# A change to a kernel

A Trainium2 kernel in Tile. Each change is traced through the code before it is run; then its result is given, and at the end why.

## The reference

~~~python
import numpy as np
import jax
import jax.numpy as jnp
def _softmax(x, axis=-1):
    return jax.nn.softmax(x, axis=axis)
def _gelu(x):
    return jax.nn.gelu(x, approximate=True)
def _silu(x):
    return jax.nn.silu(x)
def _sigmoid(x):
    return jax.nn.sigmoid(x)
def _layernorm(x, axis=-1, eps=1e-05):
    m = jnp.mean(x, axis=axis, keepdims=True)
    v = jnp.var(x, axis=axis, keepdims=True)
    return (x - m) / jnp.sqrt(v + eps)
def _scatter_add(tgt, idx, src, axis=0):
    return tgt.at[idx].add(src)
def _segment_sum(src, seg, n):
    return jax.ops.segment_sum(src, seg, n)
kernel_name = 'mk_gnn_preln_d1_gnn_r16_d8cdef'
def setup_inputs(seed: int=0):
    np.random.seed(seed)
    _w = jnp.asarray
    def _rec_inputs():
        import jax
        import jax.numpy as jnp
        _gk = jax.random.key(seed)
        x = -0.0002117 + 1 * jax.random.normal(jax.random.fold_in(_gk, 1), (625, 512), jnp.float32)
        _s = jax.random.randint(jax.random.fold_in(_gk, 2), (10000,), 0, 625, jnp.int32)
        _d = jax.random.randint(jax.random.fold_in(_gk, 3), (10000,), 0, 625, jnp.int32)
        _loop = jnp.arange(625, dtype=jnp.int32)
        src = jnp.concatenate([_s, _d, _loop])
        dst = jnp.concatenate([_d, _s, _loop])
        _o = jnp.argsort(dst, stable=True)
        src = src[_o]
        dst = dst[_o]
        edge_type_4 = jax.random.randint(jax.random.fold_in(_gk, 12), (20625,), 0, 4, jnp.int32)
        edge_weight = jax.random.uniform(jax.random.fold_in(_gk, 13), (20625,), jnp.float32, 0.0, 0.999995)
        return (x, src, dst, edge_type_4, edge_weight)
    x, src, dst, edge_type_4, edge_weight = _rec_inputs()
    def _L0_gnn_setup():
        import jax, jax.numpy as jnp
        import numpy as np
        DIM = 512
        NUM_REL = 4
        N_NODES = 3125
        N_EDGES = 10000
        def _layer_norm(x, g, b, eps=1e-05):
            mu = jnp.mean(x, axis=-1, keepdims=True)
            var = jnp.mean((x - mu) ** 2, axis=-1, keepdims=True)
            return (x - mu) * jax.lax.rsqrt(var + eps) * g + b
        key = jax.random.key(seed)
        ks = jax.random.split(key, 16)
        s = 1.0 / np.sqrt(DIM)
        inp = {'x': jax.random.normal(ks[0], (N_NODES, DIM), jnp.float32), 'edge_index': jax.random.randint(ks[1], (2, N_EDGES), 0, N_NODES, jnp.int32), 'edge_type': jax.random.randint(ks[2], (N_EDGES,), 0, NUM_REL, jnp.int32), 'edge_weight': jax.random.uniform(ks[3], (N_EDGES,), jnp.float32), 'W_self': jax.random.uniform(ks[4], (DIM, DIM), jnp.float32, -s, s), 'b_self': jnp.zeros((DIM,), jnp.float32), 'W_rel': jax.random.uniform(ks[5], (NUM_REL, DIM, DIM), jnp.float32, -s, s), 'b_rel': jnp.zeros((NUM_REL, DIM), jnp.float32), 'ln1_g': jnp.ones((DIM,), jnp.float32), 'ln1_b': jnp.zeros((DIM,), jnp.float32), 'ln2_g': jnp.ones((DIM,), jnp.float32), 'ln2_b': jnp.zeros((DIM,), jnp.float32), 'W_ffn1': jax.random.uniform(ks[6], (DIM, 2 * DIM), jnp.float32, -s, s), 'b_ffn1': jnp.zeros((2 * DIM,), jnp.float32), 'W_ffn2': jax.random.uniform(ks[7], (2 * DIM, DIM), jnp.float32, -1.0 / np.sqrt(2 * DIM), 1.0 / np.sqrt(2 * DIM)), 'b_ffn2': jnp.zeros((DIM,), jnp.float32)}
        return inp
    _L0_gnn_all = _L0_gnn_setup()
    _L0_gnn_in = {k: v for k, v in _L0_gnn_all.items() if k in ('W_self', 'b_self', 'W_rel', 'b_rel', 'ln1_g', 'ln1_b', 'ln2_g', 'ln2_b', 'W_ffn1', 'b_ffn1', 'W_ffn2', 'b_ffn2')}
    del _L0_gnn_all
    return {'x': x, 'src': src, 'dst': dst, 'edge_type_4': edge_type_4, 'edge_weight': edge_weight, 'L0_gnn_W_self': _L0_gnn_in['W_self'], 'L0_gnn_b_self': _L0_gnn_in['b_self'], 'L0_gnn_W_rel': _L0_gnn_in['W_rel'], 'L0_gnn_b_rel': _L0_gnn_in['b_rel'], 'L0_gnn_ln1_g': _L0_gnn_in['ln1_g'], 'L0_gnn_ln1_b': _L0_gnn_in['ln1_b'], 'L0_gnn_ln2_g': _L0_gnn_in['ln2_g'], 'L0_gnn_ln2_b': _L0_gnn_in['ln2_b'], 'L0_gnn_W_ffn1': _L0_gnn_in['W_ffn1'], 'L0_gnn_b_ffn1': _L0_gnn_in['b_ffn1'], 'L0_gnn_W_ffn2': _L0_gnn_in['W_ffn2'], 'L0_gnn_b_ffn2': _L0_gnn_in['b_ffn2']}
def reference(x, src, dst, edge_type_4, edge_weight, L0_gnn_W_self, L0_gnn_b_self, L0_gnn_W_rel, L0_gnn_b_rel, L0_gnn_ln1_g, L0_gnn_ln1_b, L0_gnn_ln2_g, L0_gnn_ln2_b, L0_gnn_W_ffn1, L0_gnn_b_ffn1, L0_gnn_W_ffn2, L0_gnn_b_ffn2):
    import jax
    import jax.numpy as jnp
    def _L0_gnn_ref(x, edge_index, edge_type, edge_weight, W_self, b_self, W_rel, b_rel, ln1_g, ln1_b, ln2_g, ln2_b, W_ffn1, b_ffn1, W_ffn2, b_ffn2):
        import jax, jax.numpy as jnp
        import numpy as np
        DIM = 512
        NUM_REL = 4
        N_NODES = 3125
        N_EDGES = 10000
        def _layer_norm(x, g, b, eps=1e-05):
            mu = jnp.mean(x, axis=-1, keepdims=True)
            var = jnp.mean((x - mu) ** 2, axis=-1, keepdims=True)
            return (x - mu) * jax.lax.rsqrt(var + eps) * g + b
        n = x.shape[0]
        src, dst = (edge_index[0], edge_index[1])
        xs = x[src]
        total_msg = jnp.zeros_like(xs)
        for r in range(NUM_REL):
            w_r = jnp.where(edge_type == r, edge_weight, 0.0)
            total_msg = total_msg + (xs @ W_rel[r] + b_rel[r]) * w_r[:, None]
        agg = jax.ops.segment_sum(total_msg, dst, num_segments=n)
        deg = jax.ops.segment_sum(edge_weight, dst, num_segments=n)
        agg = agg / jnp.maximum(deg, 1.0)[:, None]
        h = x @ W_self + b_self + agg
        x1 = _layer_norm(x + h, ln1_g, ln1_b)
        ffn = jax.nn.gelu(x1 @ W_ffn1 + b_ffn1, approximate=False) @ W_ffn2 + b_ffn2
        out = _layer_norm(x1 + ffn, ln2_g, ln2_b)
        return out
    edge_index = jnp.stack([src, dst])
    h = jnp.maximum(_layernorm(x, axis=-1), 0.0)
    x = x + _L0_gnn_ref(h, edge_index, edge_type_4, edge_weight, L0_gnn_W_self, L0_gnn_b_self, L0_gnn_W_rel, L0_gnn_b_rel, L0_gnn_ln1_g, L0_gnn_ln1_b, L0_gnn_ln2_g, L0_gnn_ln2_b, L0_gnn_W_ffn1, L0_gnn_b_ffn1, L0_gnn_W_ffn2, L0_gnn_b_ffn2)
    return x
_drawn_inputs = setup_inputs
def setup_inputs(seed=0):
    import zlib
    import numpy as np
    out = dict(_drawn_inputs(seed))
    spreads = {'L0_gnn_b_self': (0.0, 0.1),
     'L0_gnn_b_rel': (0.0, 0.1),
     'L0_gnn_ln1_g': (1.0, 0.2),
     'L0_gnn_ln1_b': (0.0, 0.1),
     'L0_gnn_ln2_g': (1.0, 0.2),
     'L0_gnn_ln2_b': (0.0, 0.1),
     'L0_gnn_b_ffn1': (0.0, 0.417),
     'L0_gnn_b_ffn2': (0.0, 0.1)}
    factors = {}
    for name, (base, spread) in spreads.items():
        noise = np.random.default_rng([zlib.crc32(name.encode()), seed]).standard_normal(out[name].shape)
        drawn = base * np.exp(spread * noise) if base else spread * noise
        out[name] = jnp.asarray(drawn.astype(out[name].dtype))
    for name, factor in factors.items():
        out[name] = (out[name] * factor).astype(out[name].dtype)
    return out
~~~

## The kernel

This version passes the check below. Parts that the changes do not touch are left out, as marked.

~~~python
from contextlib import ExitStack
import math
import concourse.bass as bass
import concourse.tile as tile
from concourse import mybir
from concourse.masks import make_identity
from concourse._compat import with_exitstack
F32 = mybir.dt.float32
F32R = mybir.dt.float32r
I32 = mybir.dt.int32
BF16 = mybir.dt.bfloat16
AF = mybir.ActivationFunctionType
ALU = mybir.AluOpType
P = 128
EG = 3
# ... lines 16 to 22 stand in the diff
        def edge_of(node, sign):
            q = min(node, n_nodes) / n_nodes
            return node * per_node + sign * (4.0 * math.sqrt(n_free * q * (1.0 - q)) + 1.0)
        self.window = []
        for j in range(n_tiles):
            lo = max((n for n in range(n_nodes) if edge_of(n, 1) <= j * P), default=0)
# ... lines 29 to 34 left out
        inner = [j for j in range(n_tiles) if set(self.blocks_of(j)) <= set(range(1, nb - 1))]
# ... lines 36 to 50 left out
    def lines(self):
        outer = [(b, [j for j, bs in enumerate(self.blocks) if bs == [b]]) for b in (0, len(self.first) - 1)]
        return [(b, t[0], min(len(t), most)) for (b, t), most in zip(outer, LINES)]
class Plan:
    class Op:
        pass
    BEHIND = 1.0
# ... lines 58 to 60 left out
    def op(self, engine, us, fn, after=(), take=(), give=(), lag=0.08, rank=None, order=False, level=None):
        o = Plan.Op()
        o.engine, o.us, o.fn, o.take, o.give, o.lag, o.rank, o.level = engine, us, fn, list(take), list(give), lag, rank, level
        if engine == "PE":
            o.lag = max(lag, Plan.BEHIND)
            o.us = us * Plan.LONGER
        o.after = [(a, a.us if order and a.engine == engine else a.us + (0.0 if a.engine == engine == "PE" else a.lag))
                   for a in after if a is not None]
        o.n, o.at, o.nexts, o.buffers = len(self.ops), None, [], {}
# ... lines 70 to 82 left out
    def times(self):
# ... lines 84 to 88 left out
        while left:
# ... lines 90 to 102 left out
            for o in can.values():
# ... lines 104 to 106 left out
                for k in o.take:
                    buffers[k] -= 1
                    if k in unused:
                        o.buffers.setdefault(k, []).append(unused[k].pop(0))
                for k in o.give:
                    k, of, at = (k, None, 0) if isinstance(k, str) else (*k, 0)[:3]
                    back.append((t + o.us + o.lag, k, of.buffers[k][at] if of else None))
# ... lines 114 to 123 left out
def gnn_layer(ctx, tc, x, edges, edge_line, edge_groups, w_self, w_rel, w_ffn1, w_ffn2, rows_in, bf1_in, out, n_edges):
    nc = tc.nc
    N, D = out.shape
    R = w_rel.shape[0]
    F = w_ffn1.shape[2]
    NT = edges.shape[2]
    NB = -(-N // P)
    NP = NB * P
    KD = D // P
# ... lines 133 to 136 left out
    NC = R * NB
    HOTS = 4
    OUTER = (0, NB - 1)
# ... lines 140 to 144 left out
    const = ctx.enter_context(tc.tile_pool(name="const", bufs=1))
# ... lines 146 to 150 left out
    ps_add = ctx.enter_context(tc.tile_pool(name="ps_add", bufs=1, space=bass.MemoryType.PSUM))
    mid = ctx.enter_context(tc.tile_pool(name="mid", bufs=1))
    own_buffers = {"ps": [ps.tile([P, D], F32, name=f"ps_{i}") for i in range(4)],
                   "add": [ps_add.tile([P, D], F32, name=f"add_{i}") for i in range(2)]}
# ... lines 155 to 163 left out
    early = early_stack.enter_context(tc.tile_pool(name="early", bufs=1))
    xs = const.tile([P, NB, D], F32, name="xs")
# ... lines 166 to 168 left out
    ws_sb = const.tile([P, KD, D], F32, name="ws_sb")
# ... lines 170 to 190 left out
        at = sum(n * P + 2 * NEAR + 1 for _, _, n in lines[:i])
# ... lines 192 to 227 left out
    bself_bc, g1_bc, b1_bc, g2_bc, b2_bc, bf2_bc = (
        rows[:, i * D:(i + 1) * D] for i in range(6))
    ident = const.tile([P, P], F32, name="ident")
# ... lines 231 to 235 left out
    INNER = NB - len(OUTER)
    xw = const.tile([P, 5, INNER], F32, name="xw")
    x_cols = const.tile([P, INNER, EG, 3], F32, name="x_cols")
    x_on = const.tile([P, INNER, EG - 1], F32, name="x_on")
# ... lines 240 to 247 left out
    before = early.tile([P, P], F32, name="before")
# ... lines 249 to 259 left out
    def aggregate(st, name, scaled=False):
# ... lines 261 to 263 left out
        if scaled:
            nc.vector.tensor_scalar(t[:, 0:1], mv[:, 1:2], EPS, RS ** -2, op0=ALU.add, op1=ALU.mult)
        else:
            nc.vector.tensor_scalar(t[:, 0:1], mv[:, 1:2], EPS, None, op0=ALU.add)
# ... lines 268 to 273 left out
    def turn(in_, name, n=KD):
        p = buffer("ps").rearrange("p (k q) -> p k q", q=P)
        for k in range(n):
            nc.tensor.transpose(p[:, k, :], in_[:, k * P:(k + 1) * P], ident)
# ... lines 278 to 282 left out
    hT = [const.tile([P, KD, P], F32, tag="T", name=f"hT_{b}", bufs=NB) for b in range(NB)]
    rx = const.tile([P, NB, 3], F32, name="rx")
    def pre_norm(i, mean):
        for c in (slice(0, D // 2), slice(D // 2, D)) if i == 0 else (slice(0, D),):
            nc.vector.tensor_scalar(z[:, i, c], xs[:, i, c], mean, 0.0, op0=ALU.subtract, op1=ALU.max)
        nc.vector.tensor_scalar(rx[:, i, 0:1], var_of[i], EPS, None, op0=ALU.add)
        rsqrt_pow(rx[:, i, :])
    var_of = {}
    def x_stats(i):
        st = work.tile([P, 2 if i == 0 else 1, 6], F32, tag="bn", name=f"st_x{i}", bufs=HOTS)
        w = D // st.shape[1]
        for h in range(st.shape[1]):
            nc.vector.bn_stats(st[:, h, :], xs[:, i, h * w:(h + 1) * w])
# ... lines 296 to 301 left out
    LA = 3
    CH = 2
    NL = NC - KEPT
    held = range(NL - LA * CH, NL)
    kept = {}
    stored = []
    def table_rows(r, i, between=None):
        c = r * NB + i
        cuts = (0, 3 * D // 4, D) if c == NC - 1 else (0, D)
        at = [slice(*h) for h in zip(cuts, cuts[1:])]
        p = [buffer("ps") for h in at]
        for p_, h in zip(p, at):
            for k in range(KD):
                if k == KD // 2 and between:
                    between()
                nc.tensor.matmul(p_[:, :h.stop - h.start], hT[i][:, k, :], wr_sb[r][:, k, h],
                                 start=(k == 0), stop=(k == KD - 1))
        if c >= NL:
            m = kept[c] = const.tile([P, D], F32, name=f"m_{c}")
        else:
# ... lines 322 to 324 left out
            m = kept["pair"][:, k, :]
            if c in held:
                kept[OUTER[0], c] = m
        row0 = r * NP + i * P
        for p_, h in zip(p, at):
# ... lines 330 to 335 stand in the diff
            if k0 == 0:
                p.append(buffer("ps"))
            for k in range(k0, k0 + KD // 2):
# ... lines 339 to 346 stand in the diff
    wgt = ed[:, 3, :].bitcast(F32)
    row_i = const.tile([P, NT], I32, name="row_i")
    node_i = early.tile([P, 2, NT], I32, name="node_i")
    shift = early.tile([P, 2, NT], F32, name="shift")
    n_out = const.tile([1, 1], I32, name="n_out")
    lim = early.tile([P, 4, NT], F32, name="lim")
    limits = []
    for j in range(NT):
        b0, b1 = plan[j][0], plan[j][-1]
        limits.append(window(b0, j) if b0 == b1 == OUTER[1] else (b0 * P, (b1 + 1) * P))
# ... lines 357 to 362 left out
    def edge_columns():
        nc.vector.scalar_tensor_tensor(row_i, typ_f, float(NP), src_f, op0=ALU.mult, op1=ALU.add)
# ... lines 365 to 380 left out
    NE = sum(n for _, _, n in banked_blocks)
    GW = D // NC
# ... lines 383 to 394 left out
    key_row = node_row[:, :GW * NC]
    w2 = mid.tile([P, 2, NE], F32R, name="w2")
    def outer_columns():
        ki = key[:, 0:2, :].bitcast(I32)
        nc.vector.tensor_copy(fl, ed[:, 0:3, :])
        nc.vector.tensor_scalar(shift, fl[:, 0:2, :], float(ep.gap_at), float(ep.gap), op0=ALU.is_ge, op1=ALU.mult)
# ... lines 401 to 403 left out
        for b, j0, n in banked_blocks:
            to, at = slice(k, k + n), slice(j0, j0 + n)
# ... lines 406 to 414 left out
        for _, j0, n in banked_blocks:
            to, at = slice(k, k + n), slice(j0, j0 + n)
            nc.vector.scalar_tensor_tensor(key[:, 1, to], typ_f[:, at], float(NB), key[:, 1, to],
                                           op0=ALU.mult, op1=ALU.add)
            k += n
        nc.vector.scalar_tensor_tensor(key[:, 1, :], key[:, 2, :], float(NC), key[:, 1, :],
                                       op0=ALU.mult, op1=ALU.add)
    bank = {}
    def empty_bank(k):
        b, n0, n1 = bank_of[k]
        p, t = bank[b, n0], mid.tile([P, D], F32, tag="sum", name=f"sum_{b}_{n0}", bufs=SUM)
# ... lines 426 to 432 left out
        def added():
            if starts_:
                if both > n0:
                    nc.vector.tensor_add(t[:, :(both - n0) * NC].rearrange("p (n c) -> p n c", c=NC),
# ... lines 437 to 450 left out
    OD_W = max(window(b, j)[1] - window(b, j)[0] for k, (b, j) in enumerate(outer_tiles) if not first_of_bank(k))
    def node_hots(k0, n, box):
# ... lines 453 to 455 left out
        for k in range(k0, k0 + n):
# ... lines 457 to 463 left out
            nc.vector.tensor_scalar(ow[:, :(hi - lo) * NC], key_row[:, :(hi - lo) * NC], key[:, 1, k:k + 1],
                                    None, op0=ALU.is_equal)
            box[k] = ow
    def weighted_hots(k0, n, box):
        box["ohw"] = buffer("ohw")
        for k in range(k0, k0 + n):
            for part in range(2):
                nc.scalar.activation(box["ohw"][:, k - k0, part, :], box["oh"][:, k - k0, :], AF.Copy,
                                     scale=w2[:, part, k:k + 1].bitcast(F32))
    def last_of_bank(k):
        return k + 1 == NE or first_of_bank(k + 1)
    def outer_sum(k, k0, box):
# ... lines 476 to 479 left out
        for part in range(2):
            start = part == 0 and first_of_bank(k)
            end = n1 if start else hi
            nc.tensor.matmul(bank[b, n0][:, (lo - n0) * NC:(end - n0) * NC], box["ohw"][:, k - k0, part, :],
                             box[k][:, :(end - lo) * NC], start=start, stop=(last_of_bank(k) and part == 1))
    far = const.tile([P, 2 * len(lines)], F32, name="far")
    spill, place, found, weight, cell, line_f, line_key = [], [], [], [], [], [], []
    for b, _, n in lines:
        spill.append(early.tile([P, n], F32, name=f"spill_{b}"))
        nc.gpsimd.iota(spill[-1], pattern=[[1, n]], base=P * NC * P, channel_multiplier=n,
                       allow_small_or_imprecise_dtypes=True)
        for of, name in ((place, "place"), (found, "found"), (weight, "weight")):
            of.append(early.tile([P, n], F32, name=f"{name}_{b}"))
# ... lines 493 to 497 left out
    def line_columns(i, e):
        b, _, n = lines[i]
        own = slice(NEAR, NEAR + n)
        up = early.tile([P, 2, n + 2 * NEAR + 1], F32, tag="line_up", name=f"line_up{b}", bufs=1)
        nc.vector.tensor_copy(line_f[i], line[i][:, 0:3, :])
        nc.vector.tensor_scalar(up, line_f[i][:, 0:2, :], float(ep.gap_at), float(ep.gap), op0=ALU.is_ge, op1=ALU.mult)
        nc.vector.tensor_add(line_f[i][:, 0:2, :], line_f[i][:, 0:2, :], up)
        s, d, t = (line_f[i][:, f, :] for f in range(3))
        nc.vector.scalar_tensor_tensor(t, t, float(NP), s, op0=ALU.mult, op1=ALU.add)
        nc.vector.scalar_tensor_tensor(line_key[i], t, 1024.0, d, op0=ALU.mult, op1=ALU.add)
        part = early.tile([P, n], F32, tag="line_s", name=f"line_s{b}", bufs=1)
        at = early.tile([P, n], F32, tag="line_t", name=f"line_t{b}", bufs=1)
# ... lines 510 to 513 left out
        e.tensor_scalar(part, s[:, own], 0.5 - P / 2, 1.0 / P, op0=ALU.add, op1=ALU.mult)
        e.tensor_scalar(part, part, near, None, op0=ALU.add)
        e.tensor_scalar(part, part, -near, None, op0=ALU.add)
        e.tensor_scalar(to, s[:, own], float(NC * P - 1), None, op0=ALU.mult)
        e.tensor_add(to, to, d[:, own])
        e.tensor_add(to, to, t[:, own])
        e.tensor_scalar(part, part, float(P - P * NC * P), float(-b * P), op0=ALU.mult, op1=ALU.add)
        e.tensor_sub(part, part, spill[i])
        e.tensor_add(to, to, part)
    def line_check(i):
# ... lines 524 to 526 left out
        for k, at in enumerate((2 * NEAR + 1, NEAR + 1)):
            nc.vector.scalar_tensor_tensor(junk[:, k, :], d[:, NEAR:NEAR + n], 0.0, d[:, at:at + n], op0=ALU.add,
                                           op1=(ALU.is_equal, ALU.is_gt)[k], accum_out=far[:, 2 * i + k:2 * i + k + 1])
    def line_sums(i, k0, k1):
        n, at, key = k1 - k0, slice(k0, k1), line_key[i]
# ... lines 532 to 535 left out
        nc.vector.reduce_sum(earlier, same[:, :, :NEAR], axis=mybir.AxisListType.X)
        nc.vector.scalar_tensor_tensor(earlier, earlier, 0.0, found[i][:, at], op0=ALU.is_equal, op1=ALU.mult)
        nc.vector.tensor_mul(earlier, earlier, place[i][:, at])
        nc.vector.tensor_add(cell[i][:, at], earlier, spill[i][:, at])
        nc.vector.tensor_tensor(same[:, :, NEAR:], same[:, :, NEAR:],
# ... lines 541 to 552 stand in the diff
        scattered[i].append(s.ins)
    def wait_for(i, others, reason):
        for j in others:
            tc.add_manual_dep(i.ins, j.name, mybir.DependencyInfo(mybir.DependencyClass.Sync, mybir.DependencyReason.DATA),
                              reason=reason)
    def after_stores():
        wait_for(nc.gpsimd.memset(idle[:, :2], 0.0), [*stored[:NC - 1], *sum(scattered, [])], "rows are stored")
    def load_sums(i):
        b = lines[i][0]
        sums_w[b] = const.tile([P, NC, P], F32, name=f"sums_w{b}")
        wait_for(nc.scalar.dma_start(sums_w[b], cells[i][:P * NC * P, :].rearrange("(p c n) o -> p c (n o)", p=P, c=NC)),
                 scattered[i][:-1], "all cells are there")
    rdeg = const.tile([P, NB], F32, name="rdeg")
# ... lines 566 to 572 left out
    deg_at = [(slice(0, GROUP0), slice(0, GROUP0)), (slice(GROUP0, GROUP0 + GROUPS), None),
              (slice(GROUP0 + GROUPS, ND), slice(GROUP0 + EG * GROUPS, NT))]
    def degree_columns():
# ... lines 576 to 584 left out
        for to, of in deg_at:
            if of is None:
# ... lines 587 to 589 left out
            else:
                nc.vector.tensor_copy(rel[:, to], lim[:, 2, of])
                nc.vector.tensor_copy(whole[:, to], wgt[:, of])
# ... lines 593 to 601 left out
    def group_columns():
        first = grouped(dst_f)[:, :, 0:1].to_broadcast([P, GROUPS, EG - 1])
        nc.vector.scalar_tensor_tensor(wgt_g, grouped(dst_f)[:, :, 1:], 0.0, first, op0=ALU.add, op1=ALU.not_equal,
# ... lines 605 to 608 left out
        for b in range(1, NB - 1):
            n = ep.size[b]
            nc.vector.tensor_scalar(xw[:n, 0, b - 1:b], xw[:n, 4, 0:1], float(b * P), None, op0=ALU.add)
# ... lines 612 to 617 left out
    def degree_sums(j0, nj, oc, w3):
        for j in range(j0, j0 + nj):
            s = ep.starts[deg_tiles[j]]
            lo, hi = max(s, 0), min(s + W, NP)
            for q in range(lo // D, (hi - 1) // D + 1):
                a, z_ = max(lo, q * D), min(hi, (q + 1) * D)
                if q not in pdeg:
                    pdeg[q] = buffer("add")
# ... lines 626 to 631 left out
    def first_edges():
# ... lines 633 to 636 left out
        nc.vector.tensor_scalar(x_group, first[:, :INNER], -1.0, 0.0, op0=ALU.add, op1=ALU.max)
# ... lines 638 to 656 left out
        nc.vector.reduce_sum(x_deg, x_on, axis=mybir.AxisListType.X)
        nc.vector.tensor_add(rdeg[:, 1:NB - 1], rdeg[:, 1:NB - 1], x_deg)
        nc.vector.tensor_scalar(rdeg, rdeg, 1.0, None, op0=ALU.max)
# ... lines 660 to 713 left out
    def root_steps(box, first):
        def root():
            nc.scalar.activation(box["t"][:, 1:2], box["t"][:, 0:1], AF.Sqrt)
        def improve():
            v, y, a = (box["t"][:, j:j + 1] for j in range(3))
            nc.vector.reciprocal(y, y)
            nc.vector.scalar_tensor_tensor(a, y, v, y, op0=ALU.mult, op1=ALU.mult)
            nc.vector.scalar_tensor_tensor(y, a, 3.0, y, op0=ALU.subtract, op1=ALU.mult)
        return [("root", "ACT", 0.25, root, [first]), ("r3", "DVE", 0.55, improve, ["root", "a"])]
    def feed_forward(x1T_b, box, members, name, halves=False):
# ... lines 724 to 726 left out
        def up(f):
            pu = pus[f] = buffer("ps")
            for k in range(KD):
                nc.tensor.matmul(pu[:, :nn], w1_sb[:, k, f * P:(f + 1) * P], x1T_b()[:, k, :nn],
                                 start=(k == 0), stop=(k == KD - 1))
        def act(f):
            nc.scalar.activation(box["gT"][:, f, :nn], pus[f][:, :nn], AF.Gelu, bias=bf1[:, f:f + 1])
        def down(i):
            at, zi, xi, store = members[i]
            n = at.stop - at.start
            cols = [slice(*c) for c in zip(cuts, cuts[1:])] if halves else [slice(0, D)]
# ... lines 738 to 758 left out
            def centred():
                got["a"] = buffer("ow")
                nc.vector.scalar_tensor_tensor(got["a"], got["y"], got["mean"], g2_bc,
                                               op0=ALU.subtract, op1=ALU.mult)
            def scaled():
                for c in (slice(0, 5 * D // 8), slice(5 * D // 8, D)) if halves else cols:
                    nc.vector.scalar_tensor_tensor(got["y"][:, c], got["a"][:, c], got["t"][:, 1:2], xi[:, c],
                                                   op0=ALU.mult, op1=ALU.add)
                    store(got["y"], c)
            n_f = 4 if halves else 2
# ... lines 769 to 777 left out
            norm += [] if halves else rsqrt_steps(got, "mean")
            norm.append(("a", "DVE", 0.70, centred, ["mean"]))
            norm += root_steps(got, "mean") if halves else []
# ... lines 781 to 785 left out
        n, at = ep.size[b], ep.first[b]
# ... lines 787 to 791 left out
    MS = 8
    SPINS = 4
    OD = 4
    OD1 = 3
    OH = 3
    SUM = 3
# ... lines 798 to 804 stand in the diff
    GATHER = 1.26
# ... lines 806 to 815 stand in the diff
    later_groups = [(a, min(2, NE - a)) for a in range(0, NE, 2)]
    pieces = [(0, 0, FIRST_PIECE)]
    for i, (_, _, n) in enumerate(lines):
        pieces += [(i, k, min(k + PIECE, n)) for k in range(0 if i else FIRST_PIECE, n, PIECE)]
    columns = []
    own_buffers.update(od1=[mid.tile([P, GW * NC], F32R, name=f"od1_{i}") for i in range(OD1)],
                       od=[mid.tile([P, OD_W * NC], F32R, name=f"od_{i}") for i in range(OD)],
# ... lines 823 to 828 left out
    def next_columns():
        i, k0, k1 = pieces.pop(0)
        line_sums(i, k0, k1)
        columns.extend((i, k) for k in range(k0, k1))
    with tc.manual_schedule(engines={PE, DVE, ACT, mybir.EngineType.Pool}):
# ... lines 834 to 847 left out
        for r in range(R):
            for i in range(NB):
                step = r * NB + i
# ... lines 851 to 853 left out
                while hots and (hots[0][0] + 3 <= step or step == DEGREES_AT):
                    degree_sums(*hots.pop(0)[1])
                if step + 3 < NB:
                    pre_norm(step + 3, x_stats(step + 3))
                if step == LINE_AT:
# ... lines 859 to 865 stand in the diff
                if step == COLUMNS_OF_EDGES_AT:
                    outer_columns()
                    edge_columns()
                if step == COLUMNS_OF_EDGES_AT + 1:
                    group_columns()
# ... lines 871 to 881 stand in the diff
                    for g_bc in (g1_bc, g2_bc):
                        nc.vector.tensor_scalar(g_bc, g_bc, 1.0 / RS, None, op0=ALU.mult)
                if step == DEGREES_AT:
                    spread_rows = degree_end()
                if step == SPREAD_AT:
                    spread_rows()
                    for k in range(len(lines)):
                        line_check(k)
# ... lines 890 to 900 stand in the diff
    of_sum = {}
    for j in range(NT):
        if len(plan[j]) > 1 or plan[j][0] not in OUTER:
            of_sum.setdefault(tuple(plan[j]), []).append(j)
    order_of = sorted(of_sum, key=lambda bs: (not set(bs) & set(OUTER), -bs[0] if set(bs) & set(OUTER) else bs))
    inner = [b for b in range(NB) if b not in OUTER]
    together = [[OUTER[0]], [OUTER[1]]] + [[b] for b in inner]
    G = 4
    own_buffers["ms"] = [edge.tile([P, D], F32, name=f"ms_{i}", bufs=1) for i in range(MS)]
# ... lines 910 to 919 left out
    for n, b in enumerate((OUTER[0], OUTER[1], *inner)):
        first, second, added = self_part(b)
        rank = (2, 0.1 * n) if n < len(OUTER) else (5, n)
        s0 = op("PE", 1.735, first, take=["ps"], rank=rank)
        s = op("PE", 1.735, second, after=[s0], give=["T"], lag=0.25, rank=rank)
        own[b] = op("DVE", 0.68, added, after=[s], give=[("ps", s0)], rank=(0.6,) if b in OUTER else None, level=4.5)
# ... lines 926 to 928 left out
    def gather(j, ms):
        ms[j] = buffer("ms")
        nc.gpsimd.indirect_dma_start(
            out=ms[j], out_offset=None, in_=table[:, :],
            in_offset=bass.IndirectOffsetOnAxis(ap=row_i[:, j:j + 1], axis=0))
    def first_row(j, ms, box):
        box["sum"] = buffer("add")
        nc.scalar.activation(box["sum"], ms[j], AF.Copy, scale=wgt[:, j:j + 1])
    def high(j, box):
        box["high"] = edge.tile([P, D], F32R, tag="es", name=f"eh_{j}", bufs=ES)
        nc.scalar.copy(box["high"], box["sum"])
    def low(j, box):
        box["low"] = edge.tile([P, D], F32R, tag="es", name=f"el_{j}", bufs=ES)
        nc.vector.tensor_sub(box["low"], box["sum"], box["high"].bitcast(F32))
    def parted(k, units):
        return len(units[k]) > 1 and k % PARTED[1] < PARTED[0] and k + 3 < len(units)
    def row_added(j, ms, box, parts):
        k, q = divmod(j - GROUP0, EG)
        to = box["sum"]
        if q == EG - 1 and not parts:
            to = edge.tile([P, D], F32, tag="es", name=f"es_{j}", bufs=ES)
        nc.vector.scalar_tensor_tensor(to, ms[j], wgt_g[:, k, q - 1:q], box["sum"], op0=ALU.mult, op1=ALU.add)
        box["sum"] = to
    def edge_hots(bs, units, ohs):
# ... lines 953 to 957 left out
        else:
            for q, (j_,) in enumerate(units):
                nc.vector.tensor_scalar(ohs[0][:, q, :].bitcast(F32), row, d[:, j_:j_ + 1], wgt[:, j_:j_ + 1],
                                        op0=ALU.is_equal, op1=ALU.mult)
# ... lines 962 to 965 left out
    def edge_sum(bs, k, q, last, ohs, box, j):
        if k == 0:
            acc[bs] = ps_acc.tile([P, D], F32, tag="acc", name=f"acc{bs[0]}_{len(bs)}")
        if "low" in box:
            nc.tensor.matmul(acc[bs], ohs[0][:, q, :], box["high"], start=(k == 0), stop=False)
            nc.tensor.matmul(acc[bs], ohs[0][:, q, :], box["low"], start=False, stop=last)
        else:
# ... lines 973 to 987 stand in the diff
            nc.tensor.matmul(p[:, :D // 2], zeros[:, D // 2:D // 2 + P], zeros[:, D // 2:], start=True, stop=True)
    H = P // 2
    ms = {}
    g_last, g_before, n = absorbed, None, 0
    for bs in order_of:
# ... lines 993 to 1000 left out
        for b in range(1, NB - 1):
            if bs == ((b, b + 1) if b < NB - 2 else (b,)):
                for q in range(EG - 1):
                    g_last = op("POOL", GATHER, lambda b=b, q=q: gather_first(b, q, ms), after=[g_last, first_ready],
                                take=["ms"], lag=LAND, order=True, rank=(0, n))
                    adds[b].append(op("DVE", 0.75, lambda b=b, q=q: add_first(b, q, ms), after=[g_last],
                                      give=[("ms", g_last)], lag=SLACK, rank=(0.3, n), level=0.05))
        for k, unit in enumerate(units):
# ... lines 1009 to 1016 left out
            for j in unit:
                g_before = g_last
                g_last = op("POOL", GATHER, lambda j=j: gather(j, ms), after=[g_last], take=["ms"], lag=LAND, order=True,
# ... lines 1020 to 1023 left out
            for q, (j, g) in enumerate(zip(unit, got)):
# ... lines 1025 to 1027 left out
                elif q == 0:
                    h = row0 = op("ACT", 0.69, lambda j=j, box=box: first_row(j, ms, box), after=[g],
                                  take=["add"], give=[("ms", g)], lag=SLACK, rank=rank)
                else:
                    parts = parted(k, units)
                    h = op("DVE", 0.75, lambda j=j, box=box, parts=parts: row_added(j, ms, box, parts), after=[g, h],
                           take=["es"] if whole and not parts else [],
                           give=[("ms", g)] + ([("add", row0)] if whole and not parts else []), lag=LATER, rank=rank)
                    h_last = h
                    if whole and parts:
                        h = op("ACT", 0.65, lambda j=j, box=box: high(j, box), after=[h], take=["es"], rank=rank)
                        h = op("DVE", 0.7, lambda j=j, box=box: low(j, box), after=[h], take=["es"], give=[("add", row0)], lag=0.6, rank=rank, level=0.7)
            end = unit is units[-1]
            parts = parted(k, units)
            m = op("PE", 0.47 if parts else 0.87,
                   lambda bs=bs, k=k, q=k - k0, end=end, ohs=ohs, box=box, j=unit[0]: edge_sum(bs, k, q, end, ohs, box, j),
                   after=[h, hots_op, m], take=["acc"] if k == 0 else [],
                   give=([("ms", got[0])] if len(unit) == 1 else ["es"] * (1 + parts)) + (["oh"] if unit is some[-1] else []), lag=0.25, rank=rank, level=0.25)
# ... lines 1046 to 1048 left out
        for q, b in enumerate(bs):
            half_ = slice(0, P) if len(bs) == 1 else slice(H, P) if q == 0 else slice(0, H)
# ... lines 1051 to 1053 left out
    def chunk_load(b, c, n):
        t = const.tile([P, CH, D], F32, tag="tr", name=f"tr_{b}_{c}", bufs=LA)
        kept.update({(b, c + k): t[:, k, :] for k in range(n)})
# ... lines 1057 to 1063 left out
    for i, (k0, n_) in enumerate(later_groups):
        box = {}
        rank = (0.55, i)
        big = sum(first_of_bank(k) for k in range(k0, k0 + n_))
# ... lines 1068 to 1077 left out
        for k in range(k0, k0 + n_):
# ... lines 1079 to 1084 left out
            bank_op = before_ if first else bank_op
            if last:
                steps = {}
                e = op("DVE", 0.38, lambda k=k, steps=steps: (steps.update(zip("ac", empty_bank(k))), steps["a"]()),
                       after=[before_, *banked[-1:]], rank=(0.5, i), level=0.25)
# ... lines 1090 to 1096 stand in the diff
            ld = op("SP", 0.3, lambda b=b, c=c, n=n: chunk_load(b, c, n), after=[ld], take=["tr"], lag=6.2, order=True,
                    rank=(0, i))
            here.update({(b, c + k): ld for k in range(n)})
        first, last = m[b] is None, i % NC == NC - 1
        m[b] = op("PE", 0.87, lambda b=b, c=c, first=first, last=last: chunk_sum(b, c, first, last),
                  after=[m[b], here.get((b, c)), *(banked if b == OUTER[1] else [])], take=["one"] if first else [],
                  give=["tr"] if c < NL and (c + NL) % CH == CH - 1 else [], lag=0.25, rank=(2, 2 + 0.01 * i), level=1.5)
        if i == 8:
            t = op("PE", 0.2, lambda: at_.update(copied=total_outside()), after=[m[b], first_ready], take=["ps"], lag=8.0, rank=(2, 2.085))
            t = op("DVE", 0.15, lambda: at_["copied"](), after=[t], give=[("ps", t)], lag=2.0, rank=(0.5,), level=4.5)
        if i == 2 * NC - 4:
            op("PE", 0.1, read_outside, after=[t, m[b]], rank=(2, 2.365))
    for b in OUTER:
        adds[b].append(op("DVE", 0.72, lambda b=b: add_to(b, lambda: acc[b,], slice(0, P)),
# ... lines 1111 to 1114 left out
    def copy_turned(p, b, k0, k1):
        if k0 == 0:
            x1T[b] = const.tile([P, KD, P], F32, tag="T", name=f"x1T_{b}", bufs=NB)
        nc.scalar.copy(x1T[b][:, k0:k1, :], p[k0][:, :k1 - k0, :])
    made_of = {}
    for b in range(NB):
# ... lines 1121 to 1123 left out
        for name, eng, us, fn, needs in steps:
            made[name] = op(eng, us, fn, after=[made[a] for a in needs] if needs else dep + [own[b]],
                            lag=1.0 if name == "x1" and b != inner[-1] else 0.08, take=["ow"] if name in ("a", "x1") else [],
                            give=[("ow", made["a"])] if name == "x1" else [],
                            rank=(0.4,) if b in OUTER and name != "bias" else None)
        p = {}
        parts_ = ((0, KD // 2), (KD // 2, KD)) if b == inner[-1] else ((0, KD),)
        for k0, k1 in parts_:
            t = op("PE", 0.46 / len(parts_), lambda got=got, p=p, b=b, k0=k0, k1=k1: p.update(
# ... lines 1133 to 1141 left out
    for blocks in together:
        members, n = [], 0
        last = blocks == together[-1]
        for b in blocks:
            nb_ = ep.size[b]
            members.append((slice(n, n + nb_), z[:, b, :], xs[:, b, :], lambda o, c, b=b: store_block(b, o, c)))
# ... lines 1148 to 1151 left out
        ups, downs = feed_forward(lambda b=blocks[0]: x1T[b], box, members, blocks[0], halves=last)
        gel = []
        for f, (up, act) in enumerate(ups):
# ... lines 1155 to 1159 left out
        if last:
            turned_g2 = [op("DVE", 0.4, lambda: nc.vector.tensor_scalar(g2_bc, g2_bc, -RS / 2, None, op0=ALU.mult),
                            after=turned_g2),
                         op("ACT", 1.5, lambda: nc.scalar.activation(root_of, ones, AF.Sqrt), after=gel)]
        for i, (parts, norm) in enumerate(downs):
# ... lines 1165 to 1185 left out
    for o in todo.ops:
        for k, n in o.buffers.items() if o.engine == "PRE" else ():
            assert n == [(met[k] + i) % len(own_buffers[k]) for i in range(len(n))]
            met[k] += len(n)
    with tc.If(at_["outside"] > 0):
# ... lines 1191 to 1194 left out
        nc.vector.tensor_scalar(g2_bc, g2_bc, -2 / RS, None, op0=ALU.mult)
        with tc.For_i(0, NT, 1) as j:
# ... lines 1197 to 1206 left out
            nc.vector.tensor_scalar(go, node_row, gw[:, 0:1], gw[:, 1:2],
                                    op0=ALU.is_equal, op1=ALU.mult)
# ... lines 1209 to 1217 left out
        with tc.For_i(0, NB, 1) as b:
            xb = buffer("ms")
# ... lines 1220 to 1222 left out
            mean, rt = aggregate(st, "x_again")
            rsqrt_pow(rt)
            zb = buffer("ms")
            nc.vector.tensor_scalar(zb, xb, mean, 0.0, op0=ALU.subtract, op1=ALU.max)
            nc.vector.tensor_add(xb, xb, b2_bc)
            hT_ = const.tile([P, KD, P], F32, tag="T", name="hT_again", bufs=NB)
            transposed(hT_, zb, "h_again")
# ... lines 1230 to 1237 stand in the diff
            nc.vector.tensor_copy(ext, z[:, bass.ds(b, 1), :].rearrange("p b d -> p (b d)"))
            nc.vector.scalar_tensor_tensor(zb, ext, rd, zb, op0=ALU.mult, op1=ALU.add)
            got = {}
            for _, _, _, step, _ in first_norm(zb, "again", got):
                step()
            x1T_ = const.tile([P, KD, P], F32, tag="T", name="x1T_again", bufs=NB)
            transposed(x1T_, got["x1"], "x1_again")
            box = {"gT": edge.tile([P, KF, P], F32, tag="gT", name="gT_again", bufs=GT)}
            ups, downs = feed_forward(
                lambda: x1T_, box,
                [(slice(0, P), zb, xb, lambda o, c: nc.sync.dma_start(out[bass.ds(b * NG, NG), :], o[:NG]))], "again")
# ... lines 1249 to 1251 left out
            for parts, norm in downs:
                for *_, step in parts:
                    step()
                for _, _, _, step, _ in norm:
                    if step:
                        step()
# ... lines 1258 to 1261 left out
def kernel(**inputs):
# ... lines 1263 to 1270 left out
    def tiled(v, fill):
        v = _np.concatenate([v, _np.full(nt * P - n_edges, fill, v.dtype)])
        v = v.reshape(nt, P).copy()
        at = slice(ep.group0, ep.group0 + EG * ep.groups)
# ... lines 1275 to 1287 left out
    for _, j0, n in ep.lines():
        part = slice(j0 * P, min((j0 + n) * P, n_edges))
# ... lines 1290 to 1303 left out
    for name, v in [("x", x), ("edges", edges), ("edge_line", edge_line), ("edge_groups", edge_groups), *((k, a[k]) for k in _WS), ("rows", rows), ("bf1", bf1)]:
        arrays[f"in_{name}_dram"] = v
        args.append(nc.dram_tensor(f"in_{name}_dram", v.shape, mybir.dt.from_np(v.dtype), kind="ExternalInput").ap())
    for i, (shape, dtype) in enumerate(_OUTS):
        dt = mybir.dt.from_np(_np.dtype(dtype))
        args.append(nc.dram_tensor(f"out_{i}_dram", shape, dt, kind="ExternalOutput").ap())
# ... lines 1310 to 1313 left out
~~~

## The check

Each version is built for the chip and then run in the instruction-level simulator with its race detector on. The run must end, and the outputs must be finite and agree with the reference within bounds. A version can fail by a data race, a semaphore race, a deadlock, NaN or inf, wrong values, a read of memory that it has not written, or a refusal by the build. The simulator fills memory that was never written with NaN and refuses most reads of bytes that still belong to an earlier tile. Tile gives a tile its slot at its first write; tiles of one tag take their slots in the order in which the code first writes them, while other ready work may be reordered; a deadlock over slots is found when the kernel is built.

## Change 1, to the kernel above

~~~diff
--- before.py
+++ after.py
@@ -16,7 +16,7 @@
 NEAR = 63
 PAUSE = 200
 PIECE = 8
-LINES = 999, 16
+LINES = 999, 12
 class EdgePlan:
     def __init__(self, n_nodes, n_tiles, n_free, nb):
         per_node = 1.0 + n_free / n_nodes
@@ -330,6 +330,16 @@
             nc.vector.scalar_tensor_tensor(m[:, h], p_[:, :h.stop - h.start], rx[:, i, 1:2],
                                            brel_bc[:, r * D + h.start:r * D + h.stop], op0=ALU.mult, op1=ALU.add)
             stored.append(nc.sync.dma_start(table[row0:row0 + P, h], m[:, h]).ins)
+    begun = set()
+    def accumulate(b, rows_, of, scale):
+        halves = [h for h in range(rows_.start // (P // 2), rows_.stop // (P // 2))]
+        of_kind = [[h for h in halves if ((b, h) in begun) == k] for k in (False, True)]
+        for k, hs in enumerate(of_kind):
+            if hs:
+                at = slice(hs[0] * (P // 2), (hs[-1] + 1) * (P // 2))
+                nc.vector.scalar_tensor_tensor(z[at, b, :], of[at, :], scale[at, :], z[at, b, :] if k else bself_bc[at, :],
+                                               op0=ALU.mult, op1=ALU.add)
+                begun.update((b, h) for h in hs)
     def self_part(i):
         p = []
         def half_of(k0):
@@ -339,8 +349,7 @@
                 nc.tensor.matmul(p[0], hT[i][:, k, :], ws_sb[:, k, :],
                                  start=(k == 0), stop=(k == KD - 1))
         def added():
-            nc.vector.scalar_tensor_tensor(z[:, i, :], p[0], rx[:, i, 1:2], z[:, i, :],
-                                           op0=ALU.mult, op1=ALU.add)
+            accumulate(i, slice(0, P), p[0], rx[:, i, 1:2])
         return (lambda: half_of(0)), (lambda: half_of(KD // 2)), added
     fl = const.tile([P, 3, NT], F32, name="fl")
     src_f, dst_f, typ_f = fl[:, 0, :], fl[:, 1, :], fl[:, 2, :]
@@ -541,12 +550,12 @@
                                 sliding(line[i][:, 3, :].bitcast(F32), NEAR + k0, n, NEAR + 1), op=ALU.mult)
         nc.vector.reduce_sum(weight[i][:, at], same[:, :, NEAR:], axis=mybir.AxisListType.X)
     scattered = [[] for _ in lines]
-    idle = const.tile([P, 2 * PAUSE], BF16, name="idle")
+    idle = const.tile([P, 32], BF16, name="idle")
     def scatter(i, k):
         s = nc.gpsimd.indirect_dma_start(
             out=cells[i][:, :], out_offset=bass.IndirectOffsetOnAxis(ap=cell[i][:, k:k + 1], axis=0),
             in_=weight[i][:, k:k + 1], in_offset=None)
-        nc.gpsimd.memset(idle[:, :PAUSE // 2], 0.0)
+        nc.gpsimd.memset(idle, 0.0)
         if scattered[i]:
             tc.declare_no_dep(s.ins, group=f"cells_{i}", reason="each cell is named once")
         tc.add_to_no_dep_group(f"cells_{i}", s.ins)
@@ -798,7 +807,7 @@
     WARM = 24
     ES = 8
     LAND = 3.6
-    ADDS_AT, HOTS_AT = (13, 15, 16), (17,)
+    HOTS_AT, SELF_AT = (15, 16, 17), 15
     OHS = 3
     OW = 5
     GT = 2
@@ -806,10 +815,10 @@
     SLACK = 1.2
     LATER = 0.3
     PARTED = 1, 2
-    PACE = 3.4
+    BEHIND = 5
     CELLS = 3.0
     FIRST_PIECE = 4
-    COLUMNS_AT, LINE_AT, DEGREE_HOTS_AT = (0, 2, 4, 9, 11, 12, 14), 10, (7, 8, 10, 11)
+    COLUMNS_AT, LINE_AT, DEGREE_HOTS_AT = (0, 2, 4, 8, 11, 12, 14), 10, (7, 9, 10, 11)
     COLUMNS_OF_EDGES_AT, LOAD_AT = 5, 16
     DEGREES_AT, SPREAD_AT, FIRST_AT = 13, 14, 15
     chunks = [(j0, min(DG, ND - j0)) for j0 in range(0, ND, DG)]
@@ -859,7 +868,7 @@
                     line_columns(1, nc.vector)
                 if step in COLUMNS_AT:
                     next_columns()
-                while columns and sum(len(s) for s in scattered) < PACE * (step + 1):
+                while len(columns) > (BEHIND if not pieces and step <= FIRST_AT else 0):
                     scatter(*columns.pop(0))
                 if step == LOAD_AT:
                     load_sums(0)
@@ -871,11 +880,10 @@
                     cols = degree_columns()
                 if step in DEGREE_HOTS_AT:
                     hots.append((step, degree_hots(*chunks[DEGREE_HOTS_AT.index(step)], *cols)))
-                if step in ADDS_AT:
-                    for b in range(*((0, 2), (2, 4), (4, NB))[ADDS_AT.index(step)]):
-                        nc.vector.scalar_tensor_tensor(z[:, b, :], z[:, b, :], rx[:, b, 1:2], bself_bc,
-                                                       op0=ALU.mult, op1=ALU.add)
-                        nc.vector.tensor_add(xs[:, b, :], xs[:, b, :], b2_bc)
+                if step == SELF_AT:
+                    for k in range(KD):
+                        w_k = ws_sb[:, k, k * P:(k + 1) * P]
+                        nc.vector.tensor_add(w_k, w_k, ident)
                 if step in HOTS_AT:
                     pre_hots(HOTS_AT.index(step))
                 if (r, i) == (3, 0):
@@ -890,11 +898,14 @@
                 if step == FIRST_AT:
                     first_edges()
                     load_first_edges()
+                    while columns:
+                        scatter(*columns.pop(0))
                 if step == R * NB - 3:
                     total_outside = count_outside()
             later_loads(r)
-        while columns:
-            scatter(*columns.pop(0))
+        assert not columns
+        for b in range(NB):
+            nc.gpsimd.tensor_add(xs[:, b, :], xs[:, b, :], b2_bc)
         assert not pieces and len(DEGREE_HOTS_AT) == len(chunks)
     early_stack.close()
     edge = ctx.enter_context(tc.tile_pool(name="edge", bufs=3))
@@ -973,15 +984,14 @@
             nc.tensor.matmul(acc[bs], ohs[0][:, q, :].bitcast(F32), box["sum"] if "sum" in box else ms[j],
                              start=(k == 0), stop=last)
     def add_first(b, q, ms):
-        nc.vector.scalar_tensor_tensor(z[:, b, :], ms[-b, q], x_on[:, b - 1, q:q + 1], z[:, b, :], op0=ALU.mult, op1=ALU.add)
+        accumulate(b, slice(0, P), ms[-b, q], x_on[:, b - 1, q:q + 1])
     def gather_first(b, q, ms):
         ms[-b, q] = buffer("ms")
         nc.gpsimd.indirect_dma_start(
             out=ms[-b, q], out_offset=None, in_=table[:, :],
             in_offset=bass.IndirectOffsetOnAxis(ap=x_row[:, b - 1, q:q + 1], axis=0))
     def add_to(b, of, rows_):
-        nc.vector.scalar_tensor_tensor(z[rows_, b, :], of()[rows_, :], rdeg[rows_, b:b + 1], z[rows_, b, :],
-                                       op0=ALU.mult, op1=ALU.add)
+        accumulate(b, rows_, of(), rdeg[:, b:b + 1])
     def spin(n):
         p = ps_one.tile([P, D], F32, tag="one", name="spin")
         for _ in range(n):
@@ -1090,7 +1100,7 @@
                 banked.append(op("ACT", 1.05, lambda steps=steps: steps["c"](), after=[e], give=[("ps", bank_op)], rank=(2, i), level=4.5))
     m, ld, t, here = {b: None for b in OUTER}, None, None, {}
     stay = range(NL, NC)
-    for i, (b, c) in enumerate([(OUTER[0], c) for c in (*held, *stay, *range(held[0]))]
+    for i, (b, c) in enumerate([(OUTER[0], c) for c in (NC - 2, *held, *stay[:-2], NC - 1, *range(held[0]))]
                                + [(OUTER[1], c) for c in (*range(NL), *stay)]):
         if (b, c) not in here and c < NL and (b, c) not in kept:
             n = CH - (c + NL) % CH
@@ -1230,8 +1240,7 @@
             pz = buffer("ps")
             for k in range(KD):
                 nc.tensor.matmul(pz, hT_[:, k, :], ws_sb[:, k, :], start=(k == 0), stop=(k == KD - 1))
-            nc.vector.tensor_add(zb, zb, pz)
-            nc.vector.scalar_tensor_tensor(zb, zb, rt[:, 1:2], bself_bc, op0=ALU.mult, op1=ALU.add)
+            nc.vector.scalar_tensor_tensor(zb, pz, rt[:, 1:2], bself_bc, op0=ALU.mult, op1=ALU.add)
             rd = work.tile([P, 1], F32, tag="rd", name="rd")
             nc.vector.tensor_copy(rd, dg[:, bass.ds(b, 1)])
             ext = buffer("ms")
~~~

### Trace

1. Hunks in order.
 - `LINES` 16→12: length of line 1, its `cell`/`weight`/`spill` tiles, `NE`.
 - New `accumulate`/`begun`: DVE writes to `z`, first from `bself_bc`. `added()` uses it.
 - `idle` shrinks to [P, 32]; the memset covers all of it.
 - `HOTS_AT` grows to three steps; `SELF_AT = 15` replaces `ADDS_AT`; `BEHIND` replaces `PACE`; `COLUMNS_AT` and `DEGREE_HOTS_AT` move by one step.
 - A new scatter condition; `ws_sb += ident` at step 15; the `z` scaling and `xs + b2` leave the loop.
 - A drain at `FIRST_AT`; Pool adds `b2_bc` to `xs` after the loop.
 - `add_first` and `add_to` go through `accumulate`.
 - The chunk order for `OUTER[0]` changes.
 - The fallback loop takes `pz` directly.

2. Arithmetic of the self term. Before: `z = h*r + bself`, then `+= (h@W)*r`, where `h` is the unscaled `max(x-mean, 0)`. After: `z = (h@(W+I))*r + bself`. `w_k = ws_sb[:, k, k*P:(k+1)*P]` holds rows kP+p and columns kP..kP+127, so `ident` falls on the true diagonal for k=0..3. Input `hT[i][:, k, :]` is h transposed. The values are equal up to rounding; the operands are F32.

3. Is `ident` added before `ws_sb` is loaded? Step 15 is r=3, i=0, so `later_loads(0..2)` have been issued and `later_loads(3)` has not. The load of `ws_sb` is in left-out lines. If it is issued earlier, Tile orders the DMA write before the DVE read-modify-write. The printed readers, in `self_part` and in the fallback loop, are called after the loop, so all of them see the altered weights. The load's place stays unseen.

4. Does `accumulate` begin every row exactly once? For `slice(0, P)`, halves = [0, 1]; for `slice(0, H)`, [0]; for `slice(H, P)`, [1]. Example: if a pair sum gives rows H..P of a block first, half 1 is not begun, so the base is `bself_bc[64:128]`. Then `add_first` over 0..P: `of_kind[0]=[0]` starts rows 0..63 from bias, and `of_kind[1]=[1]` adds to rows 64..127. Then `added()` finds both begun and adds. Bias enters once per row.

5. Can `begun` disagree with execution order? `accumulate` runs when a planned function is called, and that call also issues the DVE instruction. All are on DVE in that order, and `z` is read and written there under Tile's tracked dependencies. The first overwrite destroys `h`; its readers, the PE transposes into `hT`, were issued before or in the loop, so Tile adds the write-after-read wait. The removed scaling was the only other printed reader of `h`.

6. Operand legality. `scale[at, :]` is [64 or 128, 1]; `of[at, :]` is PSUM (`acc`, `p[0]`) or SBUF (`ms`). The other tensor is SBUF, so at most one input is in PSUM, as the Trainium skill's PSUM page demands. Both SBUF inputs start at `at`, hence the same quadrant, which the Vector page asks for. `rdeg[:, b:b+1]` cut by `at` equals the old `rdeg[rows_, b:b+1]`.

7. `xs + b2` on Pool: three SBUF F32 operands, no PSUM, legal. Statistics and `pre_norm` read raw `xs` by step 1 (`step + 3 < NB`). `xi`, from `xs[:, b, :]`, is read by the later DVE op; Tile supplies the cross-engine wait. Each block is added once.

8. Scatter trips. About 20625/128 → 162 tiles. Block 0 alone: 33·128 − 229 = 3995 edges, so 31 tiles; line 1 has 12. Pieces: 0–4, 4–12, 12–20, 20–28, 28–31 for line 0, then 0–8 and 8–12: seven, matching seven `COLUMNS_AT` entries. Line 1's first piece is at step 12, after `LINE_AT = 10`. While `pieces` is nonempty the limit is 0, so line 0 is fully scattered at step 11, before `load_sums(0)` at 16. At step 14 four columns remain, 4 > 5 is false; step 15 keeps them, then the `FIRST_AT` drain issues all four. `assert not columns` holds. `load_sums(1)` is unseen, but formerly the last scatters could come as late as after the loop.

9. `idle`: `after_stores` uses `idle[:, :2]`, within 32. `BEHIND` is a local name; `Plan.BEHIND` is reached through the class, so no clash.

10. Degree hots. Old 7, 8, 10, 11: at most two outstanding. New: 7 is popped at 10, 9 at 12, so after step 11 the entries 9, 10 and 11 are outstanding: three. Would a two-slot tag block? The pool of `degree_hots` is left out. Even with two slots, the release would come from PE's `degree_sums` at step 12, whose own hots are already written, and PE has four `ps` tiles in hand. No certain cycle follows.

11. `pre_hots(0..2)`: six tiles if each takes a two-tile group, as `later_groups` does. Remaining tiles of the last block number about 20, windows near 15 nodes, bank width `GW = 512//20 = 25`, roughly 3–4 tiles per bank. Six tiles then hold two or three first-of-bank entries: 2 `od1` + 4 `od`, or 3 + 3, within `OD1 = 3` and `OD = 4`; three `ohw` match `OH = 3`. The fit is tight, though it holds by this estimate.

12. Chunk order: `NC-2, *held, *stay[:-2], NC-1, *range(held[0])` is a permutation of 20 if `KEPT >= 2` (its value is left out). `first` goes by `m[b] is None` and `last` by `i`, so start/stop flags follow. `held` stays in order, so `tr` releases keep their pairs, and `kept[NC-2]` exists after the loop.

13. Fallback: `zb` is overwritten with `pz*rt + bself` after `transposed` has used it; `ws_sb` carries the identity, so the dropped `zb + pz` is covered. `pz` is the only PSUM input.

14. Weighing: no printed line gives a certain fault. The riskiest new access is the first overwrite of `z` by `accumulate`; it closes with the `begun` test evaluated in DVE issue order and the tracked wait on the transposes. What remains is slot counts and the `ws_sb` load in left-out lines. The forecast is that the version passes.

Verdict before the run: it passes the check (chance of passing: 80 in 100).

### Result

The version passed the check. It also gave the right result on a Trainium2 chip.

## Why change 1 passed

A near version gave wrong values:

~~~text
output 0 (625, 512): relative error 7.451e-02 (under 2e-2 is asked for); farthest at (251, 511): -1.9190990924835205 for -0.717103898525238
~~~

From that version to this one:

~~~diff
--- before.py
+++ after.py
@@ -331,4 +331,14 @@
                                            brel_bc[:, r * D + h.start:r * D + h.stop], op0=ALU.mult, op1=ALU.add)
             stored.append(nc.sync.dma_start(table[row0:row0 + P, h], m[:, h]).ins)
+    begun = set()
+    def accumulate(b, rows_, of, scale):
+        halves = [h for h in range(rows_.start // (P // 2), rows_.stop // (P // 2))]
+        of_kind = [[h for h in halves if ((b, h) in begun) == k] for k in (False, True)]
+        for k, hs in enumerate(of_kind):
+            if hs:
+                at = slice(hs[0] * (P // 2), (hs[-1] + 1) * (P // 2))
+                nc.vector.scalar_tensor_tensor(z[at, b, :], of[at, :], scale[at, :], z[at, b, :] if k else bself_bc[at, :],
+                                               op0=ALU.mult, op1=ALU.add)
+                begun.update((b, h) for h in hs)
     def self_part(i):
         p = []
@@ -340,6 +350,5 @@
                                  start=(k == 0), stop=(k == KD - 1))
         def added():
-            nc.vector.scalar_tensor_tensor(z[:, i, :], p[0], rx[:, i, 1:2], bself_bc,
-                                           op0=ALU.mult, op1=ALU.add)
+            accumulate(i, slice(0, P), p[0], rx[:, i, 1:2])
         return (lambda: half_of(0)), (lambda: half_of(KD // 2)), added
     fl = const.tile([P, 3, NT], F32, name="fl")
@@ -976,5 +985,5 @@
                              start=(k == 0), stop=last)
     def add_first(b, q, ms):
-        nc.vector.scalar_tensor_tensor(z[:, b, :], ms[-b, q], x_on[:, b - 1, q:q + 1], z[:, b, :], op0=ALU.mult, op1=ALU.add)
+        accumulate(b, slice(0, P), ms[-b, q], x_on[:, b - 1, q:q + 1])
     def gather_first(b, q, ms):
         ms[-b, q] = buffer("ms")
@@ -983,6 +992,5 @@
             in_offset=bass.IndirectOffsetOnAxis(ap=x_row[:, b - 1, q:q + 1], axis=0))
     def add_to(b, of, rows_):
-        nc.vector.scalar_tensor_tensor(z[rows_, b, :], of()[rows_, :], rdeg[rows_, b:b + 1], z[rows_, b, :],
-                                       op0=ALU.mult, op1=ALU.add)
+        accumulate(b, rows_, of(), rdeg[:, b:b + 1])
     def spin(n):
         p = ps_one.tile([P, D], F32, tag="one", name="spin")
~~~

The place most likely to break is the first write of `z` for each block. Change 1 drops the loop scaling that left `z` as `h*r + bias`, so until something starts the sum `z` still holds the raw `h`. The printed plan sets no order between `own[b]` (`added`) and the adds: `add_first` waits on its gather, and the printed wait on `own[b]` is that of the norm steps (`dep + [own[b]]`, with `dep` set in left-out lines). `accumulate` makes the order harmless. `z[at, b, :] if k else bself_bc[at, :]` starts a half from the bias if `(b, h)` is not in `begun`, and otherwise adds, whichever function is called first. The calls issue their DVE instructions in the same order, and Tile tracks the accesses to `z`.

In the near version, `added` always wrote `p[0]*rx + bself_bc`, while `add_first` and `add_to` always added to `z`. Any add issued before `added` landed on `h` and was then overwritten. That loses neighbour messages and leaves finite values, as in the reported relative error 7.451e-02. Which add was lost at row 251 is not named; likely one of an inner block, whose self product has the late rank `(5, n)`. The rule comes from the code. Before the change every update was `z + ...`, so order did not matter.

The trace in hindsight. The forecast was right. Steps 4 and 5 decided it: bias enters once per half, and `begun` follows the DVE issue order. One remark is false: step 8 says that the last scatters could formerly come after the loop. By its own count the old kernel had 31 + 16 = 47 columns, under `PACE * (step + 1)` = 51 at step 14, so all were issued by then; change 1 moves the last four later, to step 15, and the pass shows that this is still in time. Recounted: 31 + 12 columns give seven pieces for seven `COLUMNS_AT` entries, four columns wait for the `FIRST_AT` drain, and three degree groups are outstanding after step 11.

Steps 3, 8, 10, 11 and 12 leaned on left-out lines or estimates: the `ws_sb` load, `load_sums(1)`, the slots of `degree_hots`, the six prepared tiles, `KEPT`. The pass settles these for the check's inputs: the identity survives the load, and no slot cycle arises. The fallback of step 13 is not shown to have run.

To carry over. When a change turns an accumulator's separate initialisation into the write of one of several contributions that a planner may reorder, check that whichever contribution is issued first does the initialising, for every row range, and that no later one overwrites.
